# A change to a kernel

A Trainium2 kernel in raw Bass. Each change is traced through the code before it is run; then its result is given, and at the end why.

## The inputs

The reference program's inputs, by name, type and shape:

~~~text
L0_attn_x: float32 [2, 1024, 128]
L0_attn_miu_x: float32 [1, 1, 128]
L0_attn_lambda_: float32 [5, 1, 1, 128]
L0_attn_A_lora: float32 [128, 160]
L0_attn_B_lora: float32 [5, 32, 128]
L0_attn_td_miu: float32 [1, 1, 128]
L0_attn_td_A: float32 [128, 64]
L0_attn_td_B: float32 [64, 128]
L0_attn_u: float32 [2, 64]
L0_attn_Wr: float32 [128, 128]
L0_attn_Wk: float32 [128, 128]
L0_attn_Wv: float32 [128, 128]
L0_attn_Wg: float32 [128, 128]
L0_attn_Wo: float32 [128, 128]
L0_attn_gn_gamma: float32 [128]
L0_attn_gn_beta: float32 [128]
L0_ffn_router_w: float32 [128, 16]
L0_ffn_w1: float32 [16, 128, 256]
L0_ffn_b1: float32 [16, 256]
L0_ffn_w2: float32 [16, 256, 128]
L0_ffn_b2: float32 [16, 128]
L0_c: float32 [2, 128]
L0_wmod: float32 [128, 768]
L1_attn_Wq: float32 [128, 512]
L1_attn_Wk: float32 [128, 512]
L1_attn_Wv: float32 [128, 512]
L1_attn_Wo: float32 [512, 128]
L1_ffn_gate_w: float32 [8, 128]
L1_ffn_w1: float32 [8, 128, 704]
L1_ffn_w2: float32 [8, 704, 128]
L1_ffn_w3: float32 [8, 128, 704]
L1_c: float32 [2, 128]
L1_wmod: float32 [128, 768]
~~~

## The kernel

This version passes the check below. Parts that the changes do not touch are left out, as marked.

~~~python
from contextlib import ExitStack
import numpy as np
import concourse.bass as bass
from concourse import mybir
F32 = mybir.dt.float32
I32 = mybir.dt.int32
U32 = mybir.dt.uint32
ALU = mybir.AluOpType
ACT = mybir.ActivationFunctionType
AX = mybir.AxisListType
P = 128
BATCH, SEQ, C = 2, 1024, 128
CHUNKS = SEQ // P
TILES = BATCH * CHUNKS
LN_EPS = 1e-5
RW_HEADS, RW_DIM = 2, 64
LORA = 32
MIXES = 5
TD_RANK = 64
LEAF = 32
GN_EPS = 1e-5 * RW_HEADS
LEVELS = 7
# ... lines 23 to 29 stand in the diff
PAY0 = C
HL_HEADS, HL_DIM = 16, 32
GROUPS = HL_HEADS * HL_DIM // P
HPG = P // HL_DIM
GAMMA = 0.99
# ... lines 35 to 48 left out
PAY = C + 4
MAIN1 = FULL1 * P
EXPERT1 = 2 * F1 + (FULL1 + 1) * C
def shape_constants():
    i = np.arange(P)
    row, col = i[:, None], i[None, :]
    parts = {}
    parts["ident"] = (row == col)
    parts["before"] = (row < col)
    parts["ones"] = np.ones((P, P))
    parts["head2"] = (row // RW_DIM == col // RW_DIM)
    parts["causal"] = np.concatenate([row <= col, row < col, row <= col], axis=1)
    parts["decay_row"] = np.broadcast_to(GAMMA ** (col + 1.0), (P, P))
    parts["decay_out"] = GAMMA ** (row + 1.0)
    parts["decay_inv"] = GAMMA ** -(row + 1.0)
    s, t = row % LEAF, np.arange(LEAF)[None, :]
    leaf = [(s // 2 == t // 2) & (s <= t)]
    for m in (2, 4, 8, 16):
        leaf.append((s // (2 * m) == t // (2 * m)) & (s % (2 * m) < m) & (t % (2 * m) >= m))
    parts["leaf"] = np.concatenate(leaf, axis=1)
# ... lines 69 to 75 stand in the diff
    parts["base4"] = (row == 0) * CAP1 * np.arange(E1_LIVE)[None, :]
    parts["spare1"] = 2 * BATCH * SEQ + row + P * np.arange(2)[None, :]
    at, cols = {}, 0
    for name, a in parts.items():
        at[name] = (cols, cols + a.shape[1])
        cols += a.shape[1]
    return at, np.concatenate([np.asarray(a, np.float32) for a in parts.values()], axis=1)
CONST_AT, _ = shape_constants()
CONST_COLS = max(b for _, b in CONST_AT.values())
def bass_adaln_stack(nc, t, out):
    ctx = ExitStack()
    with ctx:
        def sb(name, shape, dt=F32):
            return ctx.enter_context(nc.sbuf_tensor(name, shape, dt))
        def sem(name):
            return ctx.enter_context(nc.semaphore(name))
        const = sb("const", [P, CONST_COLS])
        def cst(name):
            a, b = CONST_AT[name]
            return const[:, a:b]
        x_sb = sb("x_sb", [P, TILES, C])
# ... lines 97 to 102 left out
        bank = [quad[:, i, :] for i in range(4)]
        bank.append(None)
        pair = ctx.enter_context(nc.psum_tensor("pair", [P, 1024], F32))
        bank[4] = ctx.enter_context(nc.psum_tensor("bank6", [P, 512], F32))
        bank.append(ctx.enter_context(nc.psum_tensor("bank7", [P, 512], F32)))
        W1 = {n: sb(f"hla_w{n}", [P, HL_HEADS * HL_DIM]) for n in "qkv"}
        W1["o"] = sb("hla_wo", [P, GROUPS, C])
        s_w1 = sem("s_w1")
        blank = sb("blank", [P, 2, PAY])
        s_fill = sem("s_fill1")
# ... lines 113 to 118 stand in the diff
        rstd0 = sb("rstd0", [P, TILES])
        h_pay = sb("h_pay", [P, TILES, PAY0])
        h_all = h_pay[:, :, 0:C]
        router = sb("router", [P, E0])
# ... lines 123 to 126 left out
        yt = sb("e_yt", [P, TILES, C])
        weight = sb("router_weight", [P, TILES])
        slot0 = sb("slot_of_token", [P, TILES], U32)
        s_back = [sem(f"s_back{c}") for c in range(CHUNKS)]
        mx0 = sb("r_mx", [P, TILES, 8])
        oh0 = sb("r_oh", [P, TILES, E0])
        idf0 = sb("r_idf", [P, TILES])
        place0 = sb("r_place", [P, TILES])
        s_sent0, s_wall = sem("r_s_sent"), sem("s_wall")
        W0T = {n: sb(n, shape) for n, (shape, _) in rwkv_parameters(t).items()}
        halves = [pair[:, 0:512], pair[:, 512:1024]]
        wall = sb("wall", [P, E0, W0])
        with nc.cleanup_on_exit():
            rwkv_phase(nc, t, const, x_sb, x_bc, eps_pow, mod_col, mod_row, bank, pair, cst, W0T, mv0, rstd0, W1, s_w1,
                       s_w2, sbw, h_all, blank, s_fill, router, s_router, gate, s_gate,
                       wall, s_wall, mx0, oh0, idf0, place0, slot0, s_sent0)
        with nc.sbuf_tensor("hT_all", [P, TILES, P], F32) as hT_all:
            with nc.cleanup_on_exit():
                expert_phase(nc, t, const, bank + halves, cst, wall, s_wall, oh0, idf0, place0, s_sent0, mx0, gate, gate_rows,
                             s_gate, yt, weight, slot0, s_back)
                layer1_phase(nc, t, const, x_sb, x_bc, eps_pow, sbw[:, 1], mod_col, mod_row, quad, bank, pair, cst,
                             hT_all, W1, s_w1, s_w2, s_fill, gate_rows, yt, weight, slot0, s_back, wall, h_all,
# ... lines 149 to 166 left out
def rwkv_phase(nc, t, const, x_sb, x_bc, eps_pow, mod_col, mod_row, bank, pair, cst, W0T, mv, rstd, W1, s_w1, s_w2,
               sbw_all, h_all, blank, s_fill, router, s_router, gate, s_gate1, wall, s_wall, mx, oh, idf, place,
               slot, s_sent):
    with ExitStack() as ctx:
        def sb(name, shape, dt=F32):
            return ctx.enter_context(nc.sbuf_tensor(name, shape, dt))
        def sem(name):
            return nc.alloc_semaphore(name)
# ... lines 175 to 185 left out
        s_rows, s_clamp, s_sbw, s_set = sem("s_rows"), sem("s_clamp"), sem("s_sbw"), sem("s_set")
# ... lines 187 to 281 left out
        s_slab = [sem(f"s_slab{g}") for g in range(len(SLABS))]
# ... lines 283 to 294 left out
        def _(sp):
# ... lines 296 to 326 left out
            sp.dma_start(staged[TAIL1:P, :, 2 * F1 + MAIN1:],
                         blank[TAIL1:P, 0:1, 0:C].to_broadcast([P - TAIL1, E1_LIVE, C])).then_inc(s_w2, 16)
            regions = t["moe0_slots"][0:E0 * REGION, :].rearrange("(e s k p) n -> s k p e n", e=E0, k=2, p=P)
            for g, slabs in enumerate(SLABS):
                for s in slabs:
                    for k in range(2):
                        sp.dma_start(regions[s, k], blank[:, 0:1, 0:C].to_broadcast([P, E0, C])).then_inc(s_slab[g], 16)
# ... lines 334 to 340 stand in the diff
        def start(eng, i):
            if not isinstance(i, int) or i:
                eng.wait_ge(s_state, i * 3)
            eng.wait_ge(s_gT, i + 1)
        def steps(eng, front, step, tail):
            front()
            step(0, 0, True, False)
            for j in range(0, CHUNKS // 2 - 1):
                step(j * 2 + 1, 1, True, True)
                step(j * 2 + 2, 0, True, True)
            step(CHUNKS - 1, 1, False, True)
            for part in tail:
                part(CHUNKS - 1, 1)
        @block.vector
        def _(dve):
# ... lines 356 to 373 left out
            def columns(layer):
                dve.wait_ge(s_cols, layer + 1)
                cols = bank[3][:, layer * 4:(layer + 1) * 4].rearrange("p (n b) -> p n b", n=2)
                for n in range(2):
                    dve.tensor_scalar(mod_col[:, layer, n, :], cols[:, n, :], float(n), None, ALU.add).then_inc(s_colv, 1)
            def gate_rows_of(layer):
                dve.wait_ge(s_rows, 2 * layer + 1)
# ... lines 381 to 392 left out
            def norm_rows_of(layer):
                dve.wait_ge(s_rows, 2 * layer + 2)
                srows = bank[4 + layer][:, :].rearrange("p (k b n) -> p k b n", k=2, b=BATCH)
                for k in range(2):
                    dve.tensor_scalar(sbw_all[:, layer, k], srows[:, k], float(k), None, ALU.add).then_inc(s_sbw, 1)
# ... lines 398 to 421 left out
            def front():
# ... lines 423 to 440 left out
            def statistics(n, q):
# ... lines 442 to 447 left out
            def normalise(n, q):
# ... lines 449 to 452 left out
            def output(n, q):
                dve.wait_ge(s_o, n + 1)
                dve.wait_ge(s_iter, n + 1)
                dve.scalar_tensor_tensor(out=gated[:, :, :], in0=bank[4][:, 0:N].rearrange("p (b n) -> p b n", b=BATCH),
                                         scalar=0.5, in1=mod_row[:, 0, 0], op0=ALU.mult, op1=ALU.mult)\
                    .then_inc(s_gated, 1)
            def moe_input(n, q):
                dve.wait_ge(s_iter, n + 2)
                for b in range(BATCH):
                    dve.bn_stats(nst[:, b, :], x_bc[:, b, bass.ds(n, 1), :]).then_inc(s_nst, 1)
# ... lines 463 to 495 left out
            def one_hot(k):
                tiles, at, count = span(k)
                dve.wait_ge(s_ridx, at.stop + k)
                dve.tensor_copy(idf[:, at], idx[:, at, 0]).then_inc(s_ridx, 1)
                dve.wait_ge(s_ridx, at.stop + k + 1)
                dve.tensor_tensor(oh[:, at, :], cst("iota16")[:, None, :].to_broadcast([P, count, E0]),
                                  idf[:, at, None].to_broadcast([P, count, E0]), ALU.is_equal).then_inc(s_roh, 1)
            def place_of(k):
# ... lines 504 to 506 left out
                dve.tensor_tensor(places[:, at, :], ranked, oh[:, at, :], ALU.mult).then_inc(s_place, 1)
                dve.wait_ge(s_place, k * 2 + 1)
                dve.tensor_reduce(place[:, at], places[:, at, :], AX.X, ALU.add).then_inc(s_place, 1)
            def step(i, q, prepare, tail):
# ... lines 511 to 521 left out
                for m in lv:
# ... lines 523 to 528 left out
                    dve.tensor_tensor(halves(rl[m + 1], m)[:, :, 1], halves(rl[m], m)[:, :, 1],
                                      tp[:, :, 0:1].to_broadcast([P, N >> (m + 1), 1 << m]), ALU.mult).then_inc(s_r, 1)
# ... lines 531 to 539 left out
                    if m == 4:
# ... lines 541 to 545 left out
                        if tail:
                            output(i - 1, 1 - q)
# ... lines 548 to 556 left out
                dve.tensor_tensor(prod[:, :, :], scores[:, :, 0:160],
                                  cst("leaf")[:, None, :].to_broadcast([P, 4, 160]), ALU.mult).then_inc(s_prod, 1)
                dve.wait_ge(s_prod, i + 1)
                dve.tensor_reduce(leafs[:, :, :], prod[:, :, :].rearrange("p u (l n) -> p u n l", n=LEAF), AX.X,
                                  ALU.add).then_inc(s_leaf, 1)
                dve.wait_ge(s_leaf, i + 1)
                for k in range(4):
                    rows = slice(k * LEAF, (k + 1) * LEAF)
                    dve.tensor_copy(att[rows, :, rows], leafs[rows, :, :]).then_inc(s_att, 1)
                if i == CHUNKS - 1:
                    place_of(1)
                if tail:
                    moe_input(i - 1, 1 - q)
# ... lines 570 to 572 left out
                dve.tensor_tensor(kv[:, :, :], bank[5][:, N:2 * N].rearrange("p (b n) -> p b n", b=BATCH),
                                  cst("head2")[:, None, :].to_broadcast([P, BATCH, P]), ALU.mult).then_inc(s_state, 1)
# ... lines 575 to 578 left out
            def last_but_one(n, q):
                chosen(2, range(12, 14))
                one_hot(2)
            def place_last_but_one(n, q):
                place_of(2)
            def route_last(n, q):
# ... lines 585 to 591 stand in the diff
            pool.sem_inc(s_iter, 1)
            def difference(n):
                pool.wait_ge(s_ht, n * 2 + 2)
                pool.wait_ge(s_xn, n * 3 + 1)
                pool.tensor_tensor(dxa[:, :, :], hT[:, :, 0:P], hT[:, :, 1:], ALU.subtract).then_inc(s_dxa, 1)
# ... lines 597 to 607 left out
            def front():
                pool.memset(eps_pow[:, :], -0.5).then_inc(s_set, 1)
                pool.memset(blank[:, :, :], 0.0).then_inc(s_set, 1)
# ... lines 611 to 615 left out
                pool.tensor_copy(blank[:, :, C], cst("spare1")).then_inc(s_set, 1)
# ... lines 617 to 628 left out
            def add(n, q):
                pool.wait_ge(s_gated, n + 1)
                pool.tensor_tensor(x_bc[:, :, bass.ds(n, 1), :], x_bc[:, :, bass.ds(n, 1), :],
# ... lines 632 to 638 left out
            place_cb = place[:, :].rearrange("p (c b) -> p c b", b=BATCH)
            def slots_of(k):
# ... lines 641 to 643 left out
                for g, slabs in enumerate(SLABS):
                    if a <= slabs[0] < b:
                        pool.wait_ge(s_slab[g], 16 * (2 * len(slabs) + (g == len(SLABS) - 1)))
                pool.wait_ge(s_slot, k + 1)
            def send(tiles):
                for n in tiles:
                    c = n % BATCH * CHUNKS + n // BATCH
                    pool.indirect_dma_start(out=t["moe0_slots"], out_offset=bass.IndirectOffsetOnAxis(
                        ap=slot[:, c:c + 1], axis=0), in_=h_all[:, c, :], in_offset=None).then_inc(s_sent, 16)
            def step(i, q, prepare, tail):
# ... lines 654 to 699 left out
        def _(act):
# ... lines 701 to 718 left out
            def lora_tanh(n):
                act.wait_ge(s_lora, n + 1)
                act.activation(lh[:, :], bank[1][:, 0:N], ACT.Tanh).then_inc(s_lh, 1)
                rows = slice(3 * LORA, 4 * LORA)
                act.activation(lh4[rows, :], bank[1][rows, N:2 * N], ACT.Tanh).then_inc(s_lh, 1)
# ... lines 724 to 742 left out
            def front():
# ... lines 744 to 762 left out
            def step(i, q, prepare, tail):
# ... lines 764 to 803 left out
        def _(pe):
# ... lines 805 to 811 left out
            def rows(layer, parts, out):
# ... lines 813 to 817 left out
                last.then_inc(s_rows, 1)
# ... lines 819 to 828 left out
            def mix(n):
# ... lines 830 to 832 left out
                for f in range(4):
                    rows = slice(f * LORA, (f + 1) * LORA)
                    pe.matmul(mixed(f), b_pad[rows, f, :], lh[rows, :], start=True, stop=True,
                              tile_position=(f * LORA, 0))
                rows = slice(3 * LORA, 4 * LORA)
# ... lines 838 to 857 left out
            def front():
# ... lines 859 to 877 left out
            def leaf_scores(slot, k_op, r_op):
                for u in range(4):
                    h, b = u // 2, u % 2
                    rows = slice(h * RW_DIM, (h + 1) * RW_DIM)
# ... lines 882 to 886 left out
            def transpose_heads(n, q):
                pe.wait_ge(s_yn, n * 4 + 4)
                for b in range(BATCH):
                    last = pe.transpose(bank[4][:, N + b * P:N + (b + 1) * P], yn[:, b, :], cst("ident"))
                last.then_inc(s_zt, 1)
            def keep_busy(count, of=4):
                for _ in range(count):
                    pe.matmul(bank[of][:, 0:N], cst("ident"), const[:, 0:N], start=True, stop=True)
            def output(n, q):
                pe.wait_ge(s_zg, n + 1)
                for b in range(BATCH):
                    last = pe.matmul(bank[4][:, b * P:(b + 1) * P], zT[:, b, :], wT[:, 4, :], start=True, stop=True)
                last.then_inc(s_o, 1)
# ... lines 900 to 904 left out
            def logits(n):
                pe.wait_ge(s_router, 16)
                pe.wait_ge(s_rht, n + 1)
                for b in range(BATCH):
                    last = pe.matmul(bank[2][:, 256 + b * E0:256 + (b + 1) * E0], hTr[:, b, :], router[:, :], start=True,
                                     stop=True)
                last.then_inc(s_rlog, 1)
            def ranks_before(k):
                a, b = BATCHES[k]
                out, first, count = bank[3 if k == 0 else 1], a * BATCH, (b - a) * BATCH
# ... lines 915 to 922 left out
            def ranks(k):
                a, b = BATCHES[k]
                out, first, count = bank[3 if k == 0 else 1], a * BATCH, (b - a) * BATCH
# ... lines 926 to 933 left out
            def step(i, q, prepare, tail):
# ... lines 935 to 976 left out
                for b in range(BATCH):
                    for k in (0, 2):
                        s0 = b * P + k * LEAF
                        for h in range(RW_HEADS):
                            rows, at = slice(h * RW_DIM, (h + 1) * RW_DIM), (h * BATCH + b) * 256
                            pe.matmul(pair[k * LEAF:(k + 1) * LEAF, at + 224:at + 256],
                                      kl[5][rows, s0:s0 + LEAF], rl[5][rows, s0 + LEAF:s0 + 2 * LEAF], start=True,
                                      stop=True, tile_position=(h * RW_DIM, k * LEAF))
                for b in range(BATCH):
                    for h in range(RW_HEADS):
                        rows, at = slice(h * RW_DIM, (h + 1) * RW_DIM), (h * BATCH + b) * 256
                        last = pe.matmul(pair[0:64, at + 160:at + 224], kl[6][rows, b * P:b * P + 64],
                                         rl[6][rows, b * P + 64:b * P + 128], start=True, stop=True,
# ... lines 990 to 1001 left out
                else:
                    ranks_before(1)
                    ranks(1)
                    keep_busy(2, 3)
# ... lines 1006 to 1017 left out
                pe.wait_ge(s_ktm, i + 1)
                for b in range(BATCH):
                    last = pe.matmul(bank[5][:, N + b * P:N + (b + 1) * P], ktm[:, b, :], v_sb[:, b, :], start=True,
                                     stop=True, skip_group_check=True)
# ... lines 1022 to 1038 stand in the diff
            steps(pe, front, step, (drain,))
# ... lines 1040 to 1046 stand in the diff
    with ExitStack() as ctx:
        def sb(name, shape, dt=F32):
            return ctx.enter_context(nc.sbuf_tensor(name, shape, dt))
        def sem(name):
# ... lines 1051 to 1068 stand in the diff
        limit = sb("r_limit", [P, TILES])
        wdyn = sb("e_w", [P, EXTRA0, W0])
# ... lines 1071 to 1084 stand in the diff
        block = ctx.enter_context(nc.Block())
        def tr(k):
            return bank[k][:, 2 * P:3 * P]
        def down(k):
            return bank[k][:, 3 * P:4 * P]
        def weights(n):
            return wall[:, n, :] if n < E0 else wdyn[:, n - E0, :]
        @block.sync
        def _(sp):
            firsts = t["moe0_slots"][0:E0 * REGION, :].rearrange("(e r) n -> r e n", e=E0)[0:P]
            def load_weights(d):
# ... lines 1096 to 1134 stand in the diff
        def _(act):
            act.wait_ge(s_grow, 1)
            act.activation(gate_rows[:, :, :], bank[6][:, 0:E1_LIVE * C].rearrange("p (e n) -> p e n", e=E1_LIVE),
                           ACT.Copy).then_inc(s_growc, 1)
            act.activation(weight[:, :], mx[:, :, 0], ACT.Exp, scale=-1.0).then_inc(s_exp, 1)
            for n in range(ALL):
                act.wait_ge(e_up, n + 1)
                for f in range(2):
                    act.activation(hid[n % DEPTH][:, f, :], bank[n % DEPTH][:, f * P:(f + 1) * P], ACT.Gelu,
# ... lines 1144 to 1149 stand in the diff
            dve.tensor_scalar(cnt_i[:, :], cnt_i[:, :], 7, None, ALU.logical_shift_right).then_inc(s_step, 1)
            dve.wait_ge(s_step, 2)
            dve.tensor_copy(extra[:, :], cnt_i[:, :]).then_inc(s_step, 1)
            dve.wait_ge(s_step, 3)
            dve.tensor_tensor(extra[:, :], extra[:, :], cst("first16"), ALU.subtract).then_inc(s_step, 1)
            dve.wait_ge(s_step, 4)
            dve.tensor_scalar(extra[:, :], extra[:, :], 0.0, None, ALU.max).then_inc(s_step, 1)
            dve.wait_ge(s_step, 5)
# ... lines 1158 to 1178 stand in the diff
            dve.wait_ge(s_exp, 2)
            dve.reciprocal(weight[:, :], weight[:, :]).then_inc(s_exp, 1)
            def inputs(n):
                dve.wait_ge(e_xt, n + 1)
# ... lines 1183 to 1191 stand in the diff
                    dve.scalar_tensor_tensor(out=begin[:, :], in0=begin[:, :], scalar=float(P), in1=cst("shift16"),
# ... lines 1193 to 1213 stand in the diff
                if n + 2 < ALL:
                    inputs(n + 2)
                if n >= 3:
                    results(n - 3)
                if 0 <= n - 8 <= 4:
                    move(n - 8)
# ... lines 1220 to 1234 stand in the diff
                    pe.wait_ge(s_x[[b > n for _, b in LOADS].index(True)], 16)
                else:
                    pe.wait_ge(s_xd[n - E0], 16)
                if n >= DEPTH:
                    pe.wait_ge(e_y, n - DEPTH + 1)
                if n == 6:
                    pe.wait_ge(s_growc, 1)
                if n == 7:
                    pe.wait_ge(s_step, 1)
                pe.transpose(tr(n % DEPTH), xg[:, n % E0, :], cst("ident")).then_inc(e_xt, 1)
            def up(n):
# ... lines 1246 to 1250 left out
                for f in range(2):
                    last = pe.matmul(bank[n % DEPTH][:, f * P:(f + 1) * P], weights(n)[:, f * P:(f + 1) * P],
                                     xgT[n % DEPTH][:, :], start=True, stop=True)
                last.then_inc(e_up, 1)
            def down_product(n):
                pe.wait_ge(e_gelu, 2 * n + 2)
                for f in range(2):
                    pe.matmul(down(n % DEPTH), hid[n % DEPTH][:, f, :], weights(n)[:, F0 + f * P:F0 + (f + 1) * P],
                              start=(f == 0), stop=False)
                pe.matmul(down(n % DEPTH), weights(n)[:, W0 - 1:W0].to_broadcast([P, P]), cst("ident"), start=False,
                          stop=True).then_inc(e_down, 1)
            for n in range(-2, ALL + 3):
                if n + 2 < ALL:
                    transpose(n + 2)
                if 0 <= n < ALL:
# ... lines 1266 to 1268 left out
            pe.wait_ge(e_y, ALL - 1)
            for _ in range(14):
                pe.matmul(bank[0][:, 0:2 * P], cst("ident"), const[:, 0:2 * P], start=True, stop=True)
def layer1_phase(nc, t, const, x_sb, x_bc, eps_pow, sbw, mod_col, mod_row, quad, bank, pair, cst, hT_all, W, s_w1, s_w2,
                 s_fill, gate_rows, yt, weight, slot0, s_back, wall, h_all, out):
    with ExitStack() as ctx:
        def sb(name, shape, dt=F32):
            return ctx.enter_context(nc.sbuf_tensor(name, shape, dt))
        def sem(name):
            return nc.alloc_semaphore(name)
# ... lines 1279 to 1302 left out
        E = E1_LIVE
# ... lines 1304 to 1312 left out
        idf = sb("g_idf", [P, BATCH, 2])
        oh = sb("g_oh", [P, BATCH, 2, E])
        ohs = sb("g_ohs", [P, BATCH, E])
        cum = sb("g_cum", [P, BATCH, E])
        place = sb("g_place", [P, BATCH, 2, E])
# ... lines 1318 to 1330 left out
        ends = sb("g_ends", [1, E])
        step_of = sb("g_step_of", [1, E])
        le = sb("g_le", [1, TABLE1, E])
        ln = sb("g_ln", [1, TABLE1, E])
        te = sb("g_te", [1, TABLE1])
# ... lines 1336 to 1365 left out
        s_cnt, s_tab, s_table = sem("g_s_cnt"), sem("g_s_tab"), sem("g_s_table")
        NT, NB = ALL1, 3
# ... lines 1368 to 1370 left out
        xg = [sb(f"f_xg{k}", [P, 2, PAY]) for k in range(NB)]
# ... lines 1372 to 1376 left out
        yg = [sb(f"f_y{k}", [P, 2, C]) for k in range(2)]
# ... lines 1378 to 1394 left out
        def live(i, k, d, last=UNITS):
# ... lines 1396 to 1400 left out
        def steps(eng, step):
            step(0, -2)
            step(0, -1)
            for i in range(2):
                for k in range(PER):
                    step(i, k)
            for n in range(0, CHUNKS - 3):
                for k in range(PER):
                    step(n + 2, k)
            for k in range(PER + 3):
                step(CHUNKS - 1, k)
# ... lines 1412 to 1443 left out
        def _(pe):
# ... lines 1445 to 1584 left out
            def step(i, k):
# ... lines 1586 to 1598 left out
                if (i, k) == COUNT:
                    pe.wait_ge(r_cum, ROUTED1 * 2)
                    pe.wait_ge(s_ac, UNITS + 1)
                    pe.matmul(left[:, 3 * P:3 * P + E], cst("ones"), cum[:, 0, :], start=True,
                              stop=True).then_inc(s_cnt, 1)
# ... lines 1604 to 1608 left out
            def turn(n):
# ... lines 1610 to 1614 left out
                for k in range(halves(n)):
                    rows = xg[n % NB][:, k, 0:C] if n < TILES1 else pays[(CHUNKS - 1) % 2][:, k, 0, 0:C]
# ... lines 1617 to 1633 left out
            def down(n):
                w = wt[n % NB]
                pe.wait_ge(f_hid, block_of(n + 1, 0))
                if n == 0:
                    pe.wait_ge(f_blank, 2)
                for k in range(halves(n)):
                    if n:
                        pe.wait_ge(f_y, before(n - 1) + min(k + 1, halves(n - 1)))
                    cols = slice(k * P, (k + 1) * P)
                    for f in range(FULL1):
                        pe.matmul(acc[k], hid[n % 2][:, f, cols], w[:, 2 * F1 + f * C:2 * F1 + (f + 1) * C],
                                  start=(f == 0), stop=False)
                    pe.matmul(acc[k], hid[n % 2][:, FULL1, cols], w[:, 2 * F1 + MAIN1:], start=False,
                              stop=True).then_inc(f_down, 1)
# ... lines 1648 to 1664 left out
        def _(act):
# ... lines 1666 to 1672 left out
            def step(i, k):
# ... lines 1674 to 1742 left out
        def _(dve):
# ... lines 1744 to 1775 left out
            def stats(m):
                dve.wait_ge(s_x, m * BATCH + 2 * BATCH)
                for b in range(BATCH):
                    dve.bn_stats(nst[:, b, :], x_bc[:, b, bass.ds(m, 1), :]).then_inc(r_st, 1)
# ... lines 1780 to 1783 left out
            def normalise(m):
# ... lines 1785 to 1796 left out
            def logits(m):
                dve.wait_ge(r_gl, m * 2 + 2)
                for b in range(BATCH):
                    dve.tensor_reduce(lg[:, b, 0:E], gprod[:, b, :, :], AX.X, ALU.add).then_inc(r_lg, 1)
            def top2(m, count=True):
# ... lines 1802 to 1811 left out
                dve.tensor_copy(idf[:, :, :], idx[:, :, 0:2]).then_inc(r_idf, 1)
                dve.wait_ge(r_idf, m + 1)
                dve.tensor_tensor(oh[:, :, :, :],
                                  cst("iota16")[:, None, None, 0:E].to_broadcast([P, BATCH, 2, E]),
                                  idf[:, :, :, None].to_broadcast([P, BATCH, 2, E]), ALU.is_equal).then_inc(r_oh, 1)
# ... lines 1817 to 1819 left out
                dve.tensor_tensor(ohs[:, :, :], oh[:, :, 0, :], oh[:, :, 1, :], ALU.add).then_inc(r_ohs, 1)
                dve.wait_ge(r_ohs, m + 1)
                dve.tensor_tensor(cum[:, 1, :], cum[:, 0, :], ohs[:, 0, :], ALU.add).then_inc(r_cum, 1)
            def ranked(m):
# ... lines 1824 to 1827 left out
                dve.tensor_tensor(place[:, :, :, :], oh[:, :, :, :],
                                  right[:, 232:240].rearrange("p (b e) -> p b e", b=BATCH)[:, :, None, :]
                                  .to_broadcast([P, BATCH, 2, E]), ALU.mult).then_inc(r_place, 1)
# ... lines 1831 to 1847 left out
            def step(i, k):
# ... lines 1849 to 1884 left out
                if (i, k) == COUNT:
                    dve.wait_ge(s_cnt, 1)
                    dve.tensor_scalar(cnt_i[:, :], left[0:1, 3 * P:3 * P + E], float(P - 1), None, ALU.add)\
                        .then_inc(s_tab, 1)
            def early_table():
# ... lines 1890 to 1896 left out
                dve.tensor_scalar(full_base[:, :], full_e[:, :], float(CAP1), None, ALU.mult).then_inc(s_full, 1)
# ... lines 1898 to 1904 left out
            def table():
# ... lines 1906 to 1913 left out
                dve.tensor_copy(ends[:, :], cnt_i[:, :]).then_inc(s_tab, 1)
# ... lines 1915 to 1917 left out
                dve.scalar_tensor_tensor(out=nunit[:, :], in0=cst("iota16")[0:1, 0:E], scalar=-float(UNIT),
                                         in1=ends[:, :], op0=ALU.mult, op1=ALU.add).then_inc(s_tab, 1)
# ... lines 1920 to 1929 left out
                dve.tensor_tensor_scan(pair_ends[:, :], cst("ones")[0:1, 0:E], npair[:, :], 0.0, ALU.mult,
                                       ALU.add).then_inc(s_tab, 1)
                dve.wait_ge(s_tab, 10)
                dve.tensor_scalar(taken[:, 1:], pair_ends[:, :], float(WIDE1), None, ALU.min).then_inc(s_tab, 1)
# ... lines 1934 to 1941 left out
                dve.tensor_tensor_scan(ends[:, :], cst("ones")[0:1, 0:E], rest[:, :], 0.0, ALU.mult,
                                       ALU.add).then_inc(s_tab, 1)
                dve.wait_ge(s_tab, 15)
                for part, of, size in ((wide, pair_ends, WIDE1), (narrow, ends, NARROW1)):
                    dve.tensor_tensor(le[:, part, :], of[:, None, :].to_broadcast([1, size, E]),
                                      cst("iota_tile")[0:1, part, None].to_broadcast([1, size, E]),
                                      ALU.is_le).then_inc(s_tab, 1)
                dve.wait_ge(s_tab, 17)
                dve.tensor_reduce(te[:, :], le[:, :, :], AX.X, ALU.add).then_inc(s_tab, 1)
# ... lines 1951 to 1955 left out
                dve.tensor_reduce(bt[:, :], ln[:, :, :], AX.X, ALU.add).then_inc(s_tab, 1)
                dve.tensor_scalar(expert_of[:, :], te[:, :], float(E - 1), None, ALU.min).then_inc(s_tab, 1)
# ... lines 1958 to 1975 left out
                dve.tensor_scalar(row_of[:, wide], rt[:, wide], float(T1), None, ALU.mult).then_inc(s_tab, 1)
                dve.wait_ge(s_tab, 27)
                dve.tensor_scalar(row_of[:, narrow], rt[:, narrow], float(P), None, ALU.mult).then_inc(s_table, 1)
# ... lines 1979 to 2044 left out
        def _(pool):
# ... lines 2046 to 2052 left out
                pool.tensor_tensor(hT[b][:, None, :], hT_bc[:, b, bass.ds(i, 1), :], cst("ones")[:, None, :],
                                   ALU.mult).then_inc(s_hT, 1)
# ... lines 2055 to 2068 left out
            def products(m):
                for b in range(BATCH):
                    pool.wait_ge(r_h, m * BATCH + (b + 1))
                    pool.tensor_tensor(gprod[:, b, :, :], gate_rows[:, :, :],
                                       pays[m % 2][:, b, 0:1, 0:C].to_broadcast([P, E, C]), ALU.mult).then_inc(r_gl, 1)
            def payload(m):
# ... lines 2075 to 2078 left out
                pool.tensor_scalar(pay[:, :, :, C], pay[:, :, :, C], float(4 * P), None, ALU.add).then_inc(r_pay, 1)
# ... lines 2080 to 2092 left out
            for q in range(2):
                pool.tensor_scalar(pays[q][:, :, :, C], cst("pair").rearrange("p (b k) -> p b k", b=BATCH),
                                   float(2 * P * (q - 1)), None, ALU.add).then_inc(s_gset, 1)
# ... lines 2096 to 2143 left out
            def tokens(n):
# ... lines 2145 to 2147 left out
                pool.tensor_copy(token_of[n % 2][:, 0:halves(n)], xg[n % NB][:, 0:halves(n), C]).then_inc(f_tok, 1)
# ... lines 2149 to 2162 left out
            for b in range(BATCH):
# ... lines 2164 to 2168 left out
                pool.tensor_tensor(back[b][:, :, 0, :], back[b][:, :, 0, :],
                                   mod_row[:, 1, 1, b:b + 1, :].to_broadcast([P, ROUTED1, C]), ALU.mult).then_inc(f_sum, 1)
# ... lines 2171 to 2173 left out
        def _(sp):
# ... lines 2175 to 2187 left out
            def load(n):
                s = halves(n)
                rows, at = (full_row, n) if n < EARLY1 else (row_of, entry(n))
                row = sp.value_load(rows[0:1, at:at + 1], min_val=0, max_val=SLOTS1 - s * P)
# ... lines 2192 to 2215 left out
            rows = out.rearrange("b (c p) n -> b p c n", p=P)
            for b in range(BATCH):
                sp.wait_ge(f_sum, b * 3 + 3)
                sp.dma_start(rows[b][:, 0:ROUTED1, :], x_sb[:, b * CHUNKS:b * CHUNKS + ROUTED1, :]).then_inc(f_out, 16)
            for b in range(BATCH):
                sp.wait_ge(f_last, BATCH + b + 1)
                sp.dma_start(rows[b][:, ROUTED1, :], x_sb[:, b * CHUNKS + ROUTED1, :]).then_inc(f_out, 16)
# ... lines 2223 to 2266 left out
        t[name] = nc.dram_tensor(name, (SLOTS, C), F32, kind="Internal").ap()
# ... lines 2268 to 2271 left out
~~~

## The check

Each version is built for the chip and then run in the instruction-level simulator with its race detector on. The run must end, and the outputs must be finite and agree with the reference within bounds. A version can fail by a data race, a semaphore race, a deadlock, NaN or inf, wrong values, a read of memory that it has not written, or a refusal by the build. The simulator fills memory that was never written with NaN and refuses most reads of bytes that still belong to an earlier tile. The race detector takes semaphore waits and drains, with what follows from them, as order. Queue order serves between TensorE's matmuls and transposes, except in the row-tile case below; on another engine it does not order a compute instruction's write after an earlier compute instruction's read, whatever the distance. It also counts as data races, when nothing orders them, two engines on one PSUM bank and 32-partition quadrant, reads included; two matmuls from different row tiles of one tiling mode into one bank and quadrant; and two Pool instructions in which different Q7 cores both read or both write the same 16 partitions, the cores being counted from each operand's start partition. A wait on an engine's compute instruction covers its earlier compute instructions. Most reads of SBUF or PSUM bytes last written under another tensor's name are refused, padding included.

## Change 1, to the kernel above

~~~diff
--- before.py
+++ after.py
@@ -23,7 +23,7 @@
 E0, F0 = 16, 256
 EXTRA0 = (BATCH * SEQ - 1) // P
 REGION = BATCH * SEQ
-SLOTS = E0 * REGION + (2 * EXTRA0 + 1) * P
+SLOTS = E0 * REGION + (EXTRA0 + 1) * P
 BATCHES = ((0, 4), (4, 6), (6, 7), (7, 8))
 SLABS = ((0,), (1, 2), (3, 4), (5, 6, 7))
 W0 = 2 * F0 + 3
@@ -69,7 +69,8 @@
     parts["iota16"] = np.broadcast_to(np.arange(E0), (P, E0))
     parts["iota15"] = np.broadcast_to(np.arange(EXTRA0), (P, EXTRA0))
     parts["first16"] = np.broadcast_to(REGION // P * np.arange(E0) + 1, (P, E0))
-    parts["shift16"] = np.broadcast_to(E0 * REGION + EXTRA0 * P - REGION * np.arange(E0), (P, E0))
+    parts["shift16"] = np.broadcast_to(REGION - P - P * np.arange(E0), (P, E0))
+    parts["lane15"] = np.broadcast_to(row + P, (P, EXTRA0))
     parts["base16"] = (row == 0) * REGION * np.arange(E0)[None, :]
     parts["iota_tile"] = np.broadcast_to(np.concatenate([np.arange(WIDE1), np.arange(NARROW1)]), (P, TABLE1))
     parts["pair"] = 2 * (row + SEQ * np.repeat(np.arange(BATCH), 2) - P) + np.tile(np.arange(2), BATCH)
@@ -113,6 +114,7 @@
         t["moe1_slots"] = nc.dram_tensor("moe1_slots", (SLOTS1, PAY), F32, kind="Internal").ap()
         t["moe1_out"] = nc.dram_tensor("moe1_out", (2 * BATCH * SEQ + T1, C), F32, kind="Internal").ap()
         t["moe1_w"] = nc.dram_tensor("moe1_w", (E1_LIVE, P, EXPERT1), F32, kind="Internal").ap()
+        t["moe0_out"] = nc.dram_tensor("moe0_out", ((E0 + EXTRA0) * P, C), F32, kind="Internal").ap()
         t["moe0_slots"] = nc.dram_tensor("moe0_slots", (SLOTS, PAY0), F32, kind="Internal").ap()
         s_w2 = sem("s_w2")
         mv0 = sb("mv0", [P, TILES, 2])
@@ -334,7 +336,7 @@
                 if g == 1:
                     sp.dma_start(wall[:, :, :], t["experts0"].rearrange("e p n -> p e n")).then_inc(s_wall, 16)
             sp.dma_start(t["moe0_slots"][E0 * REGION:, :].rearrange("(q p) n -> p q n", p=P),
-                         blank[:, 0:1, 0:C].to_broadcast([P, 2 * EXTRA0 + 1, C])).then_inc(s_slab[len(SLABS) - 1], 16)
+                         blank[:, 0:1, 0:C].to_broadcast([P, EXTRA0 + 1, C])).then_inc(s_slab[len(SLABS) - 1], 16)
             slots = t["moe1_slots"].rearrange("(q k p) n -> k p q n", k=2, p=P)
             for k in range(2):
                 sp.dma_start(slots[k], blank[:, k:k + 1, :].to_broadcast([P, SLOTS1 // T1, PAY])).then_inc(s_fill, 16)
@@ -585,7 +587,7 @@
                 chosen(3, range(14, 16))
                 one_hot(3)
                 place_of(3)
-            steps(dve, front, step, (statistics, last_but_one, normalise, place_last_but_one, output, moe_input,
+            steps(dve, front, step, (statistics, normalise, last_but_one, output, place_last_but_one, moe_input,
                                      route_last))
         @block.gpsimd
         def _(pool):
@@ -1022,17 +1024,16 @@
                 last.then_inc(s_kv, 1)
             def drain(n, q):
                 transpose_h(n - 1)
+                logits(n - 1)
+                keep_busy(2, 3)
+                transpose_heads(n, q)
                 pe.wait_ge(s_place, 3)
                 ranks_before(2)
-                logits(n - 1)
-                keep_busy(2, 3)
+                output(n, q)
                 ranks(2)
-                transpose_heads(n, q)
-                keep_busy(4, 3)
-                output(n, q)
                 pe.wait_ge(s_place, 5)
                 ranks_before(3)
-                keep_busy(5, 3)
+                keep_busy(2, 3)
                 transpose_h(n)
                 logits(n)
                 ranks(3)
@@ -1040,7 +1041,7 @@
 def gather_results(pool, t, yt, slot, c, s_back):
     for b in range(BATCH):
         n = b * CHUNKS + c
-        pool.indirect_dma_start(out=yt[:, n, :], out_offset=None, in_=t["moe0_slots"],
+        pool.indirect_dma_start(out=yt[:, n, :], out_offset=None, in_=t["moe0_out"],
                                 in_offset=bass.IndirectOffsetOnAxis(ap=slot[:, n:n + 1], axis=0)).then_inc(s_back[c], 16)
 def expert_phase(nc, t, const, bank, cst, wall, s_wall, oh, idf, place, s_sent, mx, gate, gate_rows, s_gate, yt,
                  weight, slot, s_back):
@@ -1051,18 +1052,19 @@
             return nc.alloc_semaphore(name)
         ALL = E0 + EXTRA0
         DEPTH = len(bank)
-        HALF = 4
         LOADS = ((0, 2), (2, 4), (4, 8), (8, 12), (12, 16))
-        AT = E0 * REGION + (EXTRA0 + 1) * P
+        STORES = [(a, min(a + 4, ALL)) for a in range(0, ALL, 4)]
         cnt_i = sb("r_cnt_i", [P, E0], I32)
         extra = sb("r_extra", [P, E0])
         ends = sb("r_ends", [P, E0])
-        le = sb("r_le", [1, EXTRA0, E0])
-        skipped = sb("r_skipped", [1, EXTRA0, E0])
-        te = sb("r_te", [1, EXTRA0])
-        first = sb("r_first", [1, EXTRA0])
+        le = sb("r_le", [P, EXTRA0, E0])
+        skipped = sb("r_skipped", [P, EXTRA0, E0])
+        te = sb("r_te", [P, EXTRA0])
+        first = sb("r_first", [P, EXTRA0])
         expert = sb("expert_of_tile", [1, EXTRA0], I32)
-        row = sb("row_of_tile", [1, EXTRA0], I32)
+        rows = sb("rows_of_tile", [P, EXTRA0], U32)
+        total = sb("r_total", [P, E0])
+        home = sb("r_home", [P, TILES])
         begin = sb("r_begin", [P, E0])
         moves = sb("r_moves", [P, TILES, E0])
         moved = sb("r_moved", [P, TILES])
@@ -1071,14 +1073,13 @@
         xg = sb("e_xg", [P, E0, C])
         xgT = [sb(f"e_xgT{k}", [P, P]) for k in range(DEPTH)]
         hid = [sb(f"e_hid{k}", [P, 2, P]) for k in range(DEPTH)]
-        yg = sb("e_yg", [P, E0, C])
+        yg = sb("e_yg", [P, ALL, C])
         s_cnt, s_step, s_tile, s_exp = sem("r_s_cnt"), sem("r_s_step"), sem("r_s_tile"), sem("r_s_exp")
         s_x = [sem(f"e_s_x{g}") for g in range(len(LOADS))]
         s_move, s_slot = sem("r_s_move"), sem("r_s_slot")
         s_xd = [sem(f"e_s_xd{d}") for d in range(EXTRA0)]
         s_wt = [sem(f"e_s_wt{d}") for d in range(EXTRA0)]
-        s_out = [sem(f"e_s_out{g}") for g in range(E0 // HALF)]
-        s_outd = sem("e_s_outd")
+        s_out, s_total, s_rows = sem("e_s_out"), sem("r_s_total"), sem("r_s_rows")
         e_xt, e_xc, e_up, e_gelu, e_down, e_y = (sem("e_s_xt"), sem("e_s_xc"), sem("e_s_up"), sem("e_s_gelu"),
                                                  sem("e_s_down"), sem("e_s_y"))
         s_grow, s_growc = sem("e_s_grow"), sem("e_s_growc")
@@ -1096,39 +1097,26 @@
                 e = sp.value_load(expert[0:1, d:d + 1], min_val=0, max_val=E0 - 1)
                 sp.dma_start(wdyn[:, d, :], t["experts0"][bass.ds(e, 1), :, :].rearrange("e p n -> p (e n)"))\
                     .then_inc(s_wt[d], 16)
-            def load_x(d):
-                r = sp.value_load(row[0:1, d:d + 1], min_val=0, max_val=E0 * REGION + EXTRA0 * P)
-                sp.wait_ge(e_xt, d + 1)
-                sp.dma_start(xg[:, d, :], t["moe0_slots"][bass.ds(r, P), :]).then_inc(s_xd[d], 16)
-            def store(g):
-                sp.wait_ge(e_y, (g + 1) * HALF)
-                sp.dma_start(firsts[:, g * HALF:(g + 1) * HALF, :], yg[:, g * HALF:(g + 1) * HALF, :])\
-                    .then_inc(s_out[g], 16)
-            def store_extra(a, b):
-                sp.wait_ge(e_y, E0 + b)
-                sp.dma_start(t["moe0_slots"][AT + a * P:AT + b * P, :].rearrange("(k p) n -> p k n", p=P),
-                             yg[:, a:b, :]).then_inc(s_outd, 16)
             sp.wait_ge(s_sent, 16 * TILES)
             for g, (a, b) in enumerate(LOADS):
                 sp.dma_start(xg[:, a:b, :], firsts[:, a:b, :]).then_inc(s_x[g], 16)
-            sp.wait_ge(s_tile, 2)
-            for d in range(EXTRA0 // 2):
+            sp.wait_ge(s_tile, 1)
+            for d in range(EXTRA0):
                 load_weights(d)
-            for d in range(EXTRA0):
-                load_x(d)
-                if d + EXTRA0 // 2 < EXTRA0:
-                    load_weights(d + EXTRA0 // 2)
-                if d >= 2 * HALF and d % HALF == 0:
-                    store(d // HALF - 2)
-            store(2)
-            store(3)
-            for a, b in ((0, 4), (4, 8), (8, 12), (12, EXTRA0)):
-                store_extra(a, b)
+            for a, b in STORES:
+                sp.wait_ge(e_y, b)
+                sp.dma_start(t["moe0_out"][a * P:b * P, :].rearrange("(k p) n -> p k n", p=P), yg[:, a:b, :])\
+                    .then_inc(s_out, 16)
         @block.gpsimd
         def _(pool):
-            for g in range(E0 // HALF):
-                pool.wait_ge(s_out[g], 16)
-            pool.wait_ge(s_outd, 16 * 4)
+            pool.wait_ge(s_sent, 16 * TILES)
+            pool.wait_ge(s_rows, 1)
+            for d in range(EXTRA0):
+                pool.wait_ge(e_xt, d + 1)
+                pool.indirect_dma_start(out=xg[:, d, :], out_offset=None, in_=t["moe0_slots"],
+                                        in_offset=bass.IndirectOffsetOnAxis(ap=rows[:, d:d + 1], axis=0))\
+                    .then_inc(s_xd[d], 16)
+            pool.wait_ge(s_out, 16 * len(STORES))
             pool.wait_ge(s_slot, 1)
             gather_results(pool, t, yt, slot, 0, s_back)
         @block.scalar
@@ -1144,6 +1132,7 @@
                                    bias=weights(n)[:, 2 * F0 + f:2 * F0 + f + 1]).then_inc(e_gelu, 1)
         @block.vector
         def _(dve):
+            dve.tensor_reduce(total[:, :], oh[:, :, :].rearrange("p c e -> p e c"), AX.X, ALU.add).then_inc(s_total, 1)
             dve.wait_ge(s_cnt, 1)
             dve.tensor_scalar(cnt_i[:, :], bank[7][:, 0:E0], float(P - 1), None, ALU.add).then_inc(s_step, 1)
             dve.wait_ge(s_step, 1)
@@ -1158,21 +1147,23 @@
             dve.tensor_tensor_scan(ends[:, :], cst("ones")[:, 0:E0], extra[:, :], 0.0, ALU.mult,
                                    ALU.add).then_inc(s_step, 1)
             dve.wait_ge(s_step, 6)
-            dve.tensor_tensor(le[:, :, :], ends[0:1, None, :].to_broadcast([1, EXTRA0, E0]),
-                              cst("iota15")[0:1, :, None].to_broadcast([1, EXTRA0, E0]), ALU.is_le).then_inc(s_step, 1)
+            dve.tensor_tensor(le[:, :, :], ends[:, None, :].to_broadcast([P, EXTRA0, E0]),
+                              cst("iota15")[:, :, None].to_broadcast([P, EXTRA0, E0]), ALU.is_le).then_inc(s_step, 1)
             dve.wait_ge(s_step, 7)
             dve.tensor_reduce(te[:, :], le[:, :, :], AX.X, ALU.add).then_inc(s_step, 1)
-            dve.tensor_tensor(skipped[:, :, :], le[:, :, :], extra[0:1, None, :].to_broadcast([1, EXTRA0, E0]),
+            dve.tensor_tensor(skipped[:, :, :], le[:, :, :], extra[:, None, :].to_broadcast([P, EXTRA0, E0]),
                               ALU.mult).then_inc(s_step, 1)
             dve.wait_ge(s_step, 9)
-            dve.tensor_scalar(expert[:, :], te[:, :], float(E0 - 1), None, ALU.min).then_inc(s_tile, 1)
+            dve.tensor_scalar(expert[:, :], te[0:1, :], float(E0 - 1), None, ALU.min).then_inc(s_tile, 1)
             dve.tensor_reduce(first[:, :], skipped[:, :, :], AX.X, ALU.add).then_inc(s_step, 1)
-            dve.scalar_tensor_tensor(out=te[:, :], in0=te[:, :], scalar=float(REGION // P), in1=cst("iota15")[0:1, :],
+            dve.wait_ge(s_tile, 1)
+            dve.scalar_tensor_tensor(out=te[:, :], in0=te[:, :], scalar=float(REGION // P), in1=cst("iota15"),
                                      op0=ALU.mult, op1=ALU.add).then_inc(s_step, 1)
             dve.wait_ge(s_step, 11)
             dve.tensor_tensor(te[:, :], te[:, :], first[:, :], ALU.subtract).then_inc(s_step, 1)
             dve.wait_ge(s_step, 12)
-            dve.tensor_scalar(row[:, :], te[:, :], 1.0, float(P), ALU.add, ALU.mult).then_inc(s_tile, 1)
+            dve.scalar_tensor_tensor(out=rows[:, :], in0=te[:, :], scalar=float(P), in1=cst("lane15"), op0=ALU.mult,
+                                     op1=ALU.add).then_inc(s_rows, 1)
             dve.tensor_tensor(begin[:, :], ends[:, :], extra[:, :], ALU.subtract).then_inc(s_step, 1)
             dve.wait_ge(s_exp, 1)
             dve.tensor_scalar(weight[:, :], weight[:, :], 1.0, None, ALU.add).then_inc(s_exp, 1)
@@ -1183,9 +1174,7 @@
                 dve.tensor_copy(xgT[n % DEPTH][:, :], tr(n % DEPTH)).then_inc(e_xc, 1)
             def results(n):
                 dve.wait_ge(e_down, n + 1)
-                if n >= E0:
-                    dve.wait_ge(s_out[(n - E0) // HALF], 16)
-                dve.tensor_copy(yg[:, n % E0, :], down(n % DEPTH)).then_inc(e_y, 1)
+                dve.tensor_copy(yg[:, n, :], down(n % DEPTH)).then_inc(e_y, 1)
             def move(n):
                 if n == 0:
                     dve.wait_ge(s_step, 13)
@@ -1193,21 +1182,23 @@
                                              op0=ALU.mult, op1=ALU.add).then_inc(s_move, 1)
                     dve.tensor_scalar(limit[:, :], idf[:, :], float(REGION), float(P), ALU.mult, ALU.add)\
                         .then_inc(s_move, 1)
+                    dve.scalar_tensor_tensor(out=home[:, :], in0=idf[:, :], scalar=float(P - REGION), in1=place[:, :],
+                                             op0=ALU.mult, op1=ALU.add).then_inc(s_move, 1)
                 elif n == 1:
                     dve.wait_ge(s_move, 1)
                     dve.tensor_tensor(moves[:, :, :], oh[:, :, :],
                                       begin[:, None, :].to_broadcast([P, TILES, E0]), ALU.mult).then_inc(s_move, 1)
                 elif n == 2:
-                    dve.wait_ge(s_move, 3)
+                    dve.wait_ge(s_move, 4)
                     dve.tensor_reduce(moved[:, :], moves[:, :, :], AX.X, ALU.add).then_inc(s_move, 1)
                     dve.tensor_tensor(limit[:, :], place[:, :], limit[:, :], ALU.is_ge).then_inc(s_move, 1)
                 elif n == 3:
-                    dve.wait_ge(s_move, 5)
+                    dve.wait_ge(s_move, 6)
                     dve.tensor_tensor(moved[:, :], moved[:, :], limit[:, :], ALU.mult).then_inc(s_move, 1)
-                    dve.wait_ge(s_move, 6)
-                    dve.tensor_tensor(moved[:, :], moved[:, :], place[:, :], ALU.add).then_inc(s_move, 1)
+                    dve.wait_ge(s_move, 7)
+                    dve.tensor_tensor(moved[:, :], moved[:, :], home[:, :], ALU.add).then_inc(s_move, 1)
                 elif n == 4:
-                    dve.wait_ge(s_move, 7)
+                    dve.wait_ge(s_move, 8)
                     dve.tensor_copy(slot[:, :].rearrange("p (b c) -> p c b", b=BATCH),
                                     moved[:, :].rearrange("p (c b) -> p c b", b=BATCH)).then_inc(s_slot, 1)
             for n in range(-2, ALL + 3):
@@ -1220,15 +1211,14 @@
         @block.tensor
         def _(pe):
             pe.matmul(bank[7][:, 0:E0], cst("ones"), cst("base16"), start=True, stop=False)
-            for n in range(TILES):
-                last = pe.matmul(bank[7][:, 0:E0], cst("ones"), oh[:, n, :], start=False, stop=(n == TILES - 1))
-            last.then_inc(s_cnt, 1)
+            pe.wait_ge(s_total, 1)
+            pe.matmul(bank[7][:, 0:E0], cst("ones"), total[:, :], start=False, stop=True).then_inc(s_cnt, 1)
             pe.wait_ge(s_gate, 16)
             for e in range(E1_LIVE):
                 last = pe.matmul(bank[6][:, e * C:(e + 1) * C], gate[:, e:e + 1].to_broadcast([P, P]), cst("ident"),
                                  start=True, stop=True)
             last.then_inc(s_grow, 1)
-            for _ in range(6):
+            for _ in range(2):
                 pe.matmul(bank[5][:, 0:2 * P], cst("ident"), const[:, 0:2 * P], start=True, stop=True)
             def transpose(n):
                 if n < E0:
~~~

### Trace

1. The diff, hunk by hunk.
- `SLOTS` shrinks to 32768 + 16·128 = 34816 rows.
- `shift16` is new, `lane15` is added, `const` grows by 15 columns.
- New DRAM tensor `moe0_out`, 31·128 rows.
- The tail fill of `moe0_slots` covers 16 tiles (`s_slab[3]`).
- The DVE tail and the PE `drain` are reordered (banks 1 to 4, `s_place`, `s_yn`, `s_o`).
- `gather_results` reads `moe0_out`.
- `le`, `skipped`, `te`, `first` span 128 partitions; `rows`, `total`, `home` are new; `yg` has 31 tiles; `s_out`, `s_total`, `s_rows` replace five semaphores.
- SP loses `load_x`, `store`, `store_extra`; it stores to `moe0_out`; Pool gathers the extra `xg` tiles.
- DVE reduces `oh` into `total`, builds `rows` and `home`; `s_move` counts shift.
- PE counts with one matmul on `total` (bank 7); fewer filler matmuls on bank 5.

2. Is there a cycle in the new tail, n = 7? The DVE order is statistics, normalise, `chosen(2)`/`one_hot(2)`, output, `place_of(2)`, `moe_input`, `route_last`. The PE order is `transpose_h(6)`, `logits(6)`, `transpose_heads` (needs `s_yn` 32), `s_place` 3, `ranks_before(2)`, output, `ranks(2)`, `s_place` 5, and the rest.
- `place_of(1)` runs inside step 7 and gives `s_place` 3 and 4 before the tail.
- DVE output needs `s_o` 8, and PE output stands before `ranks(2)` and before the wait for 5.
- `one_hot(2)` precedes DVE output, so its result exists for `ranks(2)`.
- `place_of(2)` gives 5 before `moe_input(7)`.

The printed waits form a chain without a loop. The ACT and Pool tails are left out.

3. Do the moved matmuls meet a reader of their bank?
- `ranks_before(2)` writes `bank[1]` and still follows `pe.wait_ge(s_place, 3)`, the multiply that read `ranked` for batch 1. `ranks_before(3)` follows 5 in the same way.
- `keep_busy(2, 3)` now precedes the wait for 3. Bank 3 holds ranks only for k = 0, and step 7 already runs `keep_busy(2, 3)` earlier on the same queue.
- `logits(6)` writes `bank[2][:, 256:288]` without the wait for 3 in front. It waits `s_rht` 7, the copy of `transpose_h(6)`, whose input is chunk 6's `h`. In step 7 `moe_input(6)` is printed after `place_of(1)`, so DVE's batch-1 work lies before it. The waits of `transpose_h` themselves are left out.
- On bank 4, PE output waits `s_zg`, and DVE output waits `s_o`.

No printed pair is left open.

4. The count. `total[p, e]` is the sum of `oh[p, c, e]` over 16 tiles. `oh` is written under that name in `rwkv_phase`. The strided view has the form of the `prod` reduce, fp32 in SBUF on VectorE. PE waits `s_total` 1, then accumulates with `start=False` onto the `base16` matmul in the same columns. Matmuls complete in program order according to the Trainium skill's page "PSUM — Partial Sum Buffer". No other `start=True` touches bank 7 in between; `gate` rows go to bank 6 afterwards. With `ones` stationary, every partition receives 2048·e + count, so `extra` and `ends` are valid on all 128 partitions.

5. The table steps. `s_step` runs: scan 6, `le` 7, `te` 8, `skipped` 9, `first` 10, the rewrite of `te` 11, subtract 12, `begin` 13. `expert` reads `te[0:1]` and increments `s_tile`; `dve.wait_ge(s_tile, 1)` orders the overwrite of `te` behind that read. `s_tile` now has one increment and both waiters ask for 1. `rows` waits 12 and increments `s_rows`, so the wait for 13 in `move(0)` is still met only by `begin`.

6. Bounds of `rows`. rows = (16·te + d − first)·128 + 128 + p.
- Live tile, expert 3, its first extra: d = first, giving 48·128 + 128 + p = 3·2048 + 128 + p, the second tile of region 3.
- Dead tile: te = 16, first = all extras. The worst case is d = 14 with no extras: 270·128 + 128 + 127 = 34815, the last row of `SLOTS`.

The tail fill writes rows 32768 to 34815, and the slabs 0 to 7 with k = 0, 1 fill all 2048 rows of each region. All values lie below 2^24. The fill count on `s_slab[3]` is unchanged: the tail fill is still one DMA. Every gathered row has been written.

7. Pool's gathers into `xg[:, d, :]`. Pool waits `s_sent` 256, `s_rows` 1, and `e_xt` d + 1. For d = 0 the transpose of tile 0 has read `xg[:, 0]`, after its `s_x[0]` wait. For d = 7 it needs `e_xt` 8, and for d = 14 `e_xt` 15. Transpose 16 + d waits `s_xd[d]` 16, one semaphore per DMA. Transposes 0 to 15 need nothing from Pool, and `rows` is issued before DVE's loop. An indirect DMA on GpSimd with a U32 SBUF offset is a legal pairing.

8. Stores. ALL = 31, so `STORES` is (0,4), (4,8) … (28,31), eight DMAs. SP waits `e_y` 4, 8 … 31; each value is the copy of the last tile in the slice. The removed `s_out` wait in `results` guarded reuse of `yg[:, n % E0]`. Each tile now has its own column and is written once, so no overwrite remains. Eight DMAs share `s_out`. The Trainium skill's page "DMA: Bandwidth & Descriptors" warns that partial counts on a shared semaphore prove nothing, but Pool waits for 128, the full sum. All 3968 rows of `moe0_out` are then written. SP issues all 15 weight loads before its first `e_y` wait, so no expert tile starves.

9. Slot arithmetic. `limit` = 2048·e + 128 is compared with `place`, so `place` = 2048·e + rank, and `home` = 128·e + rank.
- Rank 5 of expert 2 gives row 261, tile 2, lane 5.
- Rank ≥ 128 adds 128·begin + 1920 − 128·e, giving 2048 + 128·begin + (rank − 128). That is tile 16 + begin onward, where `yg[:, 16 + d]` is stored.
- The highest row is below 31·128, since at most 15 extras exist.

The mapping agrees with the stores.

10. `s_move`. `move(0)` gives 1, 2, 3. `moves` waits 1 for `begin` and gives 4. The wait for 4 covers `moves`, `limit` and `home`; then come 5 and 6. The waits for 6, 7 and 8 each follow the producing line. The write of `slot` lies behind the scatters that read it, through `s_sent`, `s_x` and `e_xt`. Pool waits `s_slot` 1 before gathering.

11. Space. `yg` grows by 7680 bytes per partition, `total` and `home` add 64 each, `const` 60. `rows` replaces `row` at equal width. The total cannot be formed because allocations are left out. The net semaphore count falls by two. Dead tiles compute expert 15 on zeros, which is finite.

12. Weighing. No fault follows from the printed lines. The residual risks, in the order they would be met, are SBUF space at the build, and an unseen bank reader in the reordered tail. The riskiest new access is the gather into `xg[:, d, :]` through `rows`. It is closed by `pool.wait_ge(s_rows, 1)` and `pool.wait_ge(e_xt, d + 1)`, with its top row 34815 inside the tensor. The version is expected to pass.

Verdict before the run: it passes the check (chance of passing: 74 in 100).

### Result

The version passed the check.

## Why change 1 passed

A near version failed with a data race:

~~~text
RaceCondition: Single-core race (core 0)
WRITE(r_te) without proper synchronization with prior op READ(r_te) which is DVE instruction #574, but this WRITE is only synchronized with DVE instructions through #573.
Prior Instruction I-4117 : DVE TensorScalarPtr wait:S[r_s_step]>=9 out=[dt.int32@expert_of_tile_set:[[15, 1], [1, 15]]] in=[dt.float32@r_te_set:[[15, 1], [1, 15]], 15] op0=AluOpType.min reverse0=False op1=AluOpType.bypass reverse1=False apply_transpose=False is_tensor_scalar_addr=False is_scalar_tensor_tensor=False is_tensor_tensor_scan=False negate_second_output=False  update:S[r_s_tile]++1
[cut]
~~~

From that version to this one:

~~~diff
--- before.py
+++ after.py
@@ -1157,4 +1157,5 @@
             dve.tensor_scalar(expert[:, :], te[0:1, :], float(E0 - 1), None, ALU.min).then_inc(s_tile, 1)
             dve.tensor_reduce(first[:, :], skipped[:, :, :], AX.X, ALU.add).then_inc(s_step, 1)
+            dve.wait_ge(s_tile, 1)
             dve.scalar_tensor_tensor(out=te[:, :], in0=te[:, :], scalar=float(REGION // P), in1=cst("iota15"),
                                      op0=ALU.mult, op1=ALU.add).then_inc(s_step, 1)
~~~

The weak place was the in-place rewrite of `te` on VectorE. `dve.tensor_scalar(expert[:, :], te[0:1, :], ...)` reads `te`, and two instructions later `dve.scalar_tensor_tensor(out=te[:, :], in0=te[:, :], ...)` overwrites it. The deciding rule is the check's: outside TensorE, queue order does not order a compute instruction's write after an earlier compute instruction's read; a semaphore wait does. The change adds `dve.wait_ge(s_tile, 1)`, and the read carries the only remaining increment of `s_tile`.

The near version lacks that one line. Its message names the read: I-4117, DVE instruction #574, the `min` from `r_te` into `expert_of_tile`. The write is synchronized only through #573, likely `skipped` via `dve.wait_ge(s_step, 9)`; the writer is not printed in the message, and is likely that rewrite.

The kernel before the change has the same pair on one partition with no wait between, and passed; no printed line protected it. The Trainium skill's page "VectorE: DVE Perf Modes" measures stale same-engine reads after writes and reports no write overtaking an earlier instruction's read, so harm on a chip is unsettled (not run).

The trace in hindsight. Step 5 decided it: it named `dve.wait_ge(s_tile, 1)` as the line ordering the overwrite of `te` behind the read for `expert`. Step 12 ranked the `xg` gather as riskiest instead. Step 11's "The net semaphore count falls by two" holds: four `s_out`, plus `s_outd`, are replaced by three; the byte counts 7680, 64 and 60 also hold. Step 1's "`shift16` is new" holds only for its values, since the name stood in the kernel before. No other slip is found in the steps. Steps 2 and 3 rested on left-out waits in `transpose_h`, `logits` readers and the ACT and Pool tails; step 11 could not form the space total. The pass settles both doubts for the build and the simulator only.

To carry over. When a VectorE instruction overwrites a tile in place soon after another VectorE instruction read it, find a wait that covers the reader, such as one on the reader's own increment or on a later compute instruction's, or an explicit drain, before the write. A passing base without such a wait is no proof once the shapes change.
